# A change to a kernel

A Trainium2 kernel in raw Bass. Each change is traced through the code before it is run; then its result is given, and at the end why.

## The inputs

The reference program's inputs, by name, type and shape:

~~~text
x: float32 [64, 128, 128]
adj: float32 [64, 128, 128]
L0_gnn_att_w: float32 [256]
L0_gnn_att_b: float32 []
L1_gnn_W1: float32 [256, 128]
L1_gnn_b1: float32 [128]
L1_gnn_W2: float32 [128, 128]
L1_gnn_b2: float32 [128]
L1_gnn_gamma: float32 [128]
L1_gnn_beta: float32 [128]
~~~

## The kernel

This version passes the check below. Parts that the changes do not touch are left out, as marked.

~~~python
from contextlib import ExitStack
import concourse.bass as bass
from concourse import mybir
NB = 64
N = 128
D = 128
GB = 4
NG = NB // GB
W = GB * N
CH = 4
T = CH * 128
TILES = GB + 1
# ... lines 13 to 20 left out
ROW_STEPS, COL_STEPS, DENSE_ROW_STEPS = 28, 14, 8
# ... lines 22 to 31 left out
GROUP_STEPS = """loaded adj_loaded adjt_loaded xt_loaded xm2 lr sqx x2 x2m lpn pn pcl at1 at2 xcol lrc rowsb rowst_ps rowst d2 bj_ps
lg bjs esig esigc lse den nm denc lnn lnd ls lsc uu ucl l1 l2 qe q2e w0 dl w1 wt mm sw xmp sqm sws uqm lun un zz ez
ga tx hh bns bna vare lv rs x1s x1a x1t_ps x1t scan degs dega off offc mid rank vt bsq bdiff bad
held bc bm rbm rpn xmr mmr run th dec rd newton
fin1 fin2 fin3 fbns fbna fvare flv frs fout stored rows frows cols""".split()
# ... lines 37 to 39 left out
def two_graph_layers(nc, x_n, x_t, adj_n, adj_t, att_w, att_b, W1, b1, W2, b2, gamma, beta,
                     c_f32, c_fp16, c_sel, out, groups=NG):
    with ExitStack() as ctx:
        def sb(name, shape, dt=F32):
            return ctx.enter_context(nc.sbuf_tensor(name, shape, dt))
        sem = {n: ctx.enter_context(nc.semaphore(f"s_{n}"))
                                 for n in GROUP_STEPS + ["e_" + b for b in BATCH_STEPS] + ONCE_STEPS
                                 + ["dense_" + d for d in DENSE_STEPS]
                                 }
# ... lines 49 to 89 left out
        sqx, bjs, esig, lse, den, nm, lnn, lnd, ls, uw, ucl, l1, l2, qe, q2e, w0, dl, w1, wt = (
            sb(n, [128, W]) for n in "sqx bjs esig lse den nm lnn lnd ls uw ucl l1 l2 qe q2e w0 dl w1 wt".split())
# ... lines 92 to 107 left out
        lrs = sb("lrs", [128, 2 * GB])
        sws = sb("sws", [128, 2 * GB])
# ... lines 110 to 113 left out
        offc = sb("offc", [128, GB])
# ... lines 115 to 142 left out
        g_adj, g_adjt, g_rows, g_out = adjs[:, 0:128], adjt[:, 0:128], sqx[:, 0:128], fo[:, 0:128]
        g_ss, g_lv, g_r, g_w, g_deg, g_var, g_lv2, g_rs = (fbns[:, k:k + 1] for k in range(8))
        g_tiny = dict(vare=g_var, rs=g_rs, ra=fbns[:, 8:9], rb=fbns[:, 9:10], rsn=fbns[:, 10:11])
        g_bns, g_mv = bns[:, 0:6], mv[:, 0:2]
        banks = [ctx.enter_context(nc.psum_tensor(f"bank{k}", [128, 512], F32)) for k in range(8)]
        vg_ps, h_ps, y_ps = (b[:, :] for b in banks[0:3])
        o_ps, ie_ps, off_ps = banks[3][:, 0:128], banks[3][:, 128:128 + CH], banks[3][:, 136:136 + GB]
        lg_ps = banks[4][:, :]
        d2_ps = banks[5][:, :]
        m_ps = banks[7][:, :]
        tab_ps = [banks[4][:, :], banks[7][:, :]]
        bj_ps = banks[6][:, :]
        lr_ps, rt_ps, sw_ps = banks[6][:, 0:8], banks[6][:, 64:128].bitcast(BF16), banks[6][:, 128:136]
        def grp(t, g, width=W):
            return t[:, bass.ds(g * width, width)]
        def bt(t, b, width=128):
            return t[:, bass.ds(b * width, width)]
        def cut(u):
            return slice(128 * u, 128 * (u + 1))
        def wide(a):
            return a.rearrange("p (b n) -> p b n", b=GB)
        def spread(col):
            return col.unsqueeze(2).to_broadcast([128, GB, 128])
        def settle(eng):
            eng.wait_ge(sem["ones"], 2)
# ... lines 168 to 186 left out
        def reuse(g, k):
            if first(g) and k < 3:
                return None
            return TILES * g + k - (5, 3, 3, 2, 2)[k] + 1
        def first(g):
            return isinstance(g, int) and g == 0
# ... lines 193 to 203 left out
        def _(sp):
# ... lines 205 to 224 left out
            def load_x(g):
                if not first(g):
                    sp.wait_ge(sem["d2"], g)
                    sp.wait_ge(sem["lr"], g)
# ... lines 229 to 253 left out
        def _(pool):
            tt = nc.gpsimd.tensor_tensor
            ones_c = ones_f[:, 0:GB]
            cols, rows = Chain(pool, sem["cols"], COL_STEPS), Chain(pool, sem["rows"], ROW_STEPS)
# ... lines 258 to 264 left out
            def rank_edges(g):
                settle(pool)
                pool.wait_ge(sem["scan"], g + 1)
                pool.wait_ge(sem["offc"], g + 1)
                if not first(g):
                    pool.wait_ge(sem["vt"], g)
                tt(wide(rank[:, :]), wide(scan[:, :]), spread(offc[:, :]), ALU.add).then_inc(sem["rank"], 1)
# ... lines 272 to 274 left out
            def weights(g):
# ... lines 276 to 291 left out
            def hold(g):
# ... lines 293 to 295 left out
                pool.wait_ge(sem["cols"], COL_STEPS * g + COL_STEPS)
# ... lines 297 to 300 left out
            def cols_1(g):
                cols.start(g)
# ... lines 303 to 308 left out
                cols(tt(vv[:, BB, :], c["bc"], ones_c, ALU.mult), wait=False)
                cols(tt(vv[:, X2, :], c["x2"], ones_c, ALU.mult), wait=False)
# ... lines 311 to 314 left out
                cols(tt(c["hbm"], c["bm"], half_c[:, :], ALU.mult))
                cols(tt(c["be"], c["hbm"], c["bc"], ALU.mult), wait=False)
            def cols_2(g):
                pool.wait_ge(sem["at1"], g + 1)
                pool.wait_ge(sem["at2"], g + 1)
                cols(tt(c["dat"], c["at1"], c["at2"], ALU.subtract))
                pool.wait_ge(sem["rpn"], g + 1)
                cols(tt(c["fac0"], c["dat"], c["rpn"], ALU.mult))
                cols(tt(c["fac"], c["fac0"], half_c[:, :], ALU.mult))
                pool.wait_ge(sem["lrc"], g + 1)
                cols(tt(vv[:, RR, :], lrs[:, 1:2 * GB:2], c["fac"], ALU.mult), wait=False)
                cols(tt(c["lcol"], lrs[:, 0:2 * GB:2], c["fac"], ALU.mult))
                cols(tt(vv[:, LL, :], c["lcol"], attb[:, :].to_broadcast([128, GB]), ALU.add))
            def split_rows(g):
# ... lines 329 to 331 left out
                cols(tt(rowsb[:, 0:ROWS], vals[:, :], ones_r, ALU.mult))
                cols(tt(q1[:, :], vals[:, :], rowsb[:, 0:ROWS], ALU.subtract))
                cols(tt(rowsb[:, ROWS:2 * ROWS], q1[:, :], ones_r, ALU.mult))
                cols(tt(q2[:, :], q1[:, :], rowsb[:, ROWS:2 * ROWS], ALU.subtract))
                tt(rowsb[:, 2 * ROWS:3 * ROWS], q2[:, :], ones_r, ALU.mult).then_inc(sem["rowsb"], 1)
                pool.wait_ge(sem["rowsb"], g + 1)
                cols.end()
            def rows_1(g):
                rows.start(g)
                pool.wait_ge(sem["held"], g + 1)
                pool.wait_ge(sem["sws"], g + 1)
                rows(tt(c["c1"], sws[:, 0:2 * GB:2], sws[:, 1:2 * GB:2], ALU.add))
# ... lines 344 to 392 left out
            def finish(g):
# ... lines 394 to 402 left out
                pool.wait_ge(sem["e_osb"], GB * g + GB)
# ... lines 404 to 408 left out
            def body(a, b, e, f):
# ... lines 410 to 413 left out
                    cols_2(a)
                    split_rows(a)
                if b is not None:
                    rows_1(b)
                    rows_2(b)
                    rows_3(b)
                    rows_4(b)
                    h_part(b)
# ... lines 422 to 431 stand in the diff
        @block.scalar
        def _(act):
            fn = nc.scalar.activation
            nc.scalar.preload_act_table_set("natural_log_exp_and_others")
            act.wait_ge(sem["const"], 16 * 11)
            act.wait_ge(sem["ones"], 1)
            fn(selb[:, :], self_, ACT.Copy).then_inc(sem["selb"], 1)
            fn(identb[:, :], ident, ACT.Copy).then_inc(sem["selb"], 1)
            fn(colb[:, :], col_i1, ACT.Copy).then_inc(sem["selb"], 1)
            def l0_x(g):
                act.wait_ge(sem["xt_loaded"], 16 * g + 16)
                if not first(g):
                    act.wait_ge(sem["d2"], g)
                fn(xm2[:, :], xts[:, :], ACT.Copy, scale=-2.0).then_inc(sem["xm2"], 1)
                settle(act)
                act.wait_ge(sem["loaded"], 16 * g + 16)
                if not first(g):
                    act.wait_ge(sem["x2"], g)
                fn(sqx[:, :], grp(x_all, g), ACT.Square).then_inc(sem["sqx"], 1)
            def l0_lr(g):
                act.wait_ge(sem["lr"], g + 1)
                if not first(g):
                    act.wait_ge(sem["cols"], COL_STEPS * g)
                fn(lrs[:, :], lr_ps, ACT.Copy).then_inc(sem["lrc"], 1)
            def l0_norm(g):
                act.wait_ge(sem["x2m"], g + 1)
                fn(c["lpn"], c["x2m"], ACT.Ln).then_inc(sem["lpn"], 1)
                act.wait_ge(sem["lpn"], g + 1)
                fn(c["pn"], c["lpn"], ACT.Exp, scale=0.5).then_inc(sem["pn"], 1)
            def l0_atanh(g):
                act.wait_ge(sem["pcl"], g + 1)
                fn(c["at1"], c["pcl"], ACT.Ln, bias=one1[:, :]).then_inc(sem["at1"], 1)
                fn(c["at2"], c["pcl"], ACT.Ln, bias=one1[:, :], scale=-1.0).then_inc(sem["at2"], 1)
            def l0_rows(g):
                act.wait_ge(sem["rowst_ps"], g + 1)
# ... lines 467 to 470 left out
                fn(rowst[:, :], rt_ps[0:PARTS * ROWS, :], ACT.Copy).then_inc(sem["rowst"], 1)
            def l0_bc(g):
                act.wait_ge(sem["bj_ps"], g + 1)
                if not first(g):
                    act.wait_ge(sem["den"], g)
                fn(bjs[:, :], bj_ps, ACT.Copy).then_inc(sem["bjs"], 1)
# ... lines 477 to 481 left out
            def l0_lse(g):
                act.wait_ge(sem["esigc"], g + 1)
                if not first(g):
                    act.wait_ge(sem["q2e"], g)
                fn(lse[:, :], esig[:, :], ACT.Ln, bias=one1[:, :]).then_inc(sem["lse"], 1)
            def l0_logs(g):
                act.wait_ge(sem["nm"], g + 1)
                fn(lnn[:, :], nm[:, :], ACT.Ln).then_inc(sem["lnn"], 1)
                act.wait_ge(sem["denc"], g + 1)
                fn(lnd[:, :], den[:, :], ACT.Ln).then_inc(sem["lnd"], 1)
# ... lines 492 to 500 left out
            def l0_w0(g):
                act.wait_ge(sem["q2e"], g + 1)
                if not first(g):
                    act.wait_ge(sem["wt"], g)
                fn(w0[:, :], q2e[:, :], ACT.Exp, scale=-1.0).then_inc(sem["w0"], 1)
            def l0_m(g):
                act.wait_ge(sem["sw"], g + 1)
                if not first(g):
                    act.wait_ge(sem["rows"], ROW_STEPS * g - ROW_STEPS + 1)
                fn(sws[:, :], sw_ps, ACT.Copy).then_inc(sem["sws"], 1)
                act.wait_ge(sem["xmp"], g + 1)
                if not first(g):
                    act.wait_ge(sem["mmr"], g)
                fn(sqm[:, :], m_ps, ACT.Square).then_inc(sem["sqm"], 1)
            def l0_un(g):
                act.wait_ge(sem["uqm"], g + 1)
                fn(c["lun"], c["uqm"], ACT.Ln).then_inc(sem["lun"], 1)
                act.wait_ge(sem["lun"], g + 1)
                fn(c["un"], c["lun"], ACT.Exp, scale=0.5).then_inc(sem["un"], 1)
            def l0_ez(g):
                act.wait_ge(sem["zz"], g + 1)
                fn(c["ez"], c["zz"], ACT.Exp, scale=2.0).then_inc(sem["ez"], 1)
# ... lines 523 to 527 left out
            def l0_x1t(g):
# ... lines 529 to 531 left out
                fn(x1t[:, :], lg_ps, ACT.Copy).then_inc(sem["x1t"], 1)
# ... lines 533 to 536 left out
            def split0(g, half):
                act.wait_ge(sem["e_tab"], 2 * g + half + 1)
                if not first(g):
                    act.wait_ge(sem["e_hps"], TILES * g)
                fn(tb[:, 2 * half:2 * half + 2, 0, :], tab_ps[half].rearrange("p (b k) -> p b k", b=2),
                   ACT.Copy).then_inc(sem["e_t0"], 1)
            def split1(g, half):
                act.wait_ge(sem["e_r1"], 2 * g + half + 1)
                fn(tb[:, 2 * half:2 * half + 2, 1, :], r1[:, half, :].rearrange("p (b k) -> p b k", b=2),
                   ACT.Copy).then_inc(sem["e_t1"], 1)
            def distance(g, k):
                q = TILES * g + k
# ... lines 549 to 560 left out
            def relu(g, k):
                q = TILES * g + k
                act.wait_ge(sem["e_hps"], q + 1)
                if not (first(g) and k == 0):
                    act.wait_ge(sem["e_yps"], q)
                fn(ht[:, :], h_ps, ACT.Relu, bias=b1c[:, :]).then_inc(sem["e_ht"], 1)
            def keep_y(g, k):
                q, s = TILES * g + k, slot(k)
                act.wait_ge(sem["e_yps"], q + 1)
                if reuse(g, k) is not None:
                    act.wait_ge(sem["e_ops"], GB * g if k == 0 else GB * g + k - 2)
                    act.wait_ge(sem["e_lnv"], reuse(g, k))
                fn(z[:, s, :], y_ps, ACT.Copy).then_inc(sem["e_z"], 1)
                if not (first(g) and k == 0):
                    act.wait_ge(sem["e_ss"], q)
                for n in range(CH):
                    last = fn(sq[:, cut(n)], y_ps[:, cut(n)], ACT.Square, accum_out=ss[:, s, n:n + 1])
                last.then_inc(sem["e_ss"], 1)
            def inv_std(g, k):
                q, s = TILES * g + k, slot(k)
                act.wait_ge(sem["e_ss"], q + 1)
                fn(lnv[:, s, :], ss[:, s, :], ACT.Ln, scale=1.0 / D, bias=eps1[:, :]).then_inc(sem["e_lnv"], 1)
                act.wait_ge(sem["e_lnv"], q + 1)
                if reuse(g, k) is not None:
                    act.wait_ge(sem["e_sit"], reuse(g, k))
                fn(rstd[:, s, :], lnv[:, s, :], ACT.Exp, scale=-0.5).then_inc(sem["e_rstd"], 1)
            def finish(g):
                act.wait_ge(sem["fvare"], g + 1)
                fn(f["lv"], f["vare"], ACT.Ln).then_inc(sem["flv"], 1)
                act.wait_ge(sem["flv"], g + 1)
                fn(f["rs"], f["lv"], ACT.Exp, scale=-0.5).then_inc(sem["frs"], 1)
            def store(g):
                act.wait_ge(sem["fout"], g + 1)
                act.dma_start(grp(out, g), fo[:, :]).then_inc(sem["stored"], 16)
# ... lines 595 to 673 stand in the diff
                with act.Fori(0, NB) as b:
                    act.wait_ge(sem["dense_loaded"], 32 * b + 32)
                    fn(g_x1, bt(x1_all, b), ACT.Copy).then_inc(sem["dense_x1"], 1)
                    act.wait_ge(sem["dense_x1t_ps"], b + 1)
                    fn(g_x1t, lg_ps[:, 0:128], ACT.Copy).then_inc(sem["dense_x1t"], 1)
                    act.wait_ge(sem["dense_hps"], b + 1)
                    fn(g_hi, h_ps[:, 0:128], ACT.Identity, bias=b1c[:, :]).then_inc(sem["dense_hidden_ready"], 1)
                    fn(g_hj, h_ps[:, 128:256], ACT.Copy).then_inc(sem["dense_hidden_ready"], 1)
                    with act.Fori(0, N) as i:
# ... lines 683 to 691 left out
                        fn(g_o[:, bass.ds(i, 1)], o_ps[:, 0:1], ACT.Copy).then_inc(sem["dense_hidden_ready"], 1)
# ... lines 693 to 698 left out
        def _(dve):
            v = nc.vector
            tt, ts, stt = v.tensor_tensor, v.tensor_scalar, v.scalar_tensor_tensor
# ... lines 702 to 711 left out
            ts(w2s[:, :], w2s[:, :], -1.0 / D, None, ALU.mult).then_inc(sem["w2sum"], 1)
            dve.wait_ge(sem["b2c"], 1)
            ts(b2s[:, :], b2s[:, :], -1.0 / D, None, ALU.mult).then_inc(sem["b2c"], 1)
            dve.wait_ge(sem["w2sum"], 2)
            ts(w2c[:, :], w2[:, :], w2s[:, :], None, ALU.add).then_inc(sem["w2c"], 1)
            dve.wait_ge(sem["b2c"], 2)
            ts(b2c[:, :], b2b[:, :], b2s[:, :], None, ALU.add).then_inc(sem["b2c"], 1)
# ... lines 719 to 722 left out
            setup(ts(b2p[:, 0, :], b2c[:, :], 1.0, None, ALU.mult))
            setup(tt(b2r[:, :], b2c[:, :], b2p[:, 0, :], ALU.subtract))
            setup(ts(b2p[:, 1, :], b2r[:, :], 1.0, None, ALU.mult))
            setup(tt(b2p[:, 2, :], b2r[:, :], b2p[:, 1, :], ALU.subtract))
            setup(ts(b2k[:, :], b2p[:, 0, :], ident[:, 0:1], None, ALU.mult))
# ... lines 728 to 731 left out
            def x_sq(g):
                dve.wait_ge(sem["sqx"], g + 1)
                if not first(g):
                    dve.wait_ge(sem["held"], g)
                    dve.wait_ge(sem["cols"], COL_STEPS * g)
                v.tensor_reduce(c["x2"], wide(sqx[:, :]), AX_X, ALU.add).then_inc(sem["x2"], 1)
                dve.wait_ge(sem["x2"], g + 1)
                ts(c["x2m"], c["x2"], MIN_NORM, None, ALU.max).then_inc(sem["x2m"], 1)
                ts(c["bc"], c["x2"], -1.0, 1.0, ALU.mult, ALU.add).then_inc(sem["bc"], 1)
                dve.wait_ge(sem["bc"], g + 1)
                if not first(g):
                    dve.wait_ge(sem["rbm"], g)
                ts(c["bm"], c["bc"], MIN_NORM, None, ALU.max).then_inc(sem["bm"], 1)
            def reciprocals(g):
                dve.wait_ge(sem["bm"], g + 1)
                v.reciprocal(c["rbm"], c["bm"]).then_inc(sem["rbm"], 1)
                dve.wait_ge(sem["pn"], g + 1)
                ts(c["pcl"], c["pn"], CLIP, None, ALU.min).then_inc(sem["pcl"], 1)
                v.reciprocal(c["rpn"], c["pn"]).then_inc(sem["rpn"], 1)
            def clip_esig(g):
                dve.wait_ge(sem["esig"], g + 1)
                ts(esig[:, :], esig[:, :], SIG_MAX, None, ALU.min).then_inc(sem["esigc"], 1)
            def pairs_a(g):
                dve.wait_ge(sem["d2"], g + 1)
                if not first(g):
                    dve.wait_ge(sem["lnn"], g)
                    dve.wait_ge(sem["lnd"], g)
                ts(nm[:, :], d2_ps, TINY, None, ALU.max).then_inc(sem["nm"], 1)
                dve.wait_ge(sem["bjs"], g + 1)
                for u in range(GB):
                    last = stt(den[:, cut(u)], bjs[:, cut(u)], c["bc"][:, u:u + 1], d2_ps[:, cut(u)], ALU.mult, ALU.add)
                last.then_inc(sem["den"], 1)
                dve.wait_ge(sem["den"], g + 1)
                ts(den[:, :], den[:, :], MIN_NORM, None, ALU.max).then_inc(sem["denc"], 1)
            def pairs_b(g):
# ... lines 767 to 770 left out
                ts(ls[:, :], ls[:, :], LOG_MIN_NORM, None, ALU.max).then_inc(sem["lsc"], 1)
# ... lines 772 to 775 left out
            def clip_u(g):
# ... lines 777 to 780 left out
                ts(ucl[:, :], uw[:, :], CLIP, None, ALU.min).then_inc(sem["ucl"], 1)
            def dot_x(g):
                dve.wait_ge(sem["mm"], g + 1)
                tt(xmp[:, :], m_ps, grp(x_all, g), ALU.mult).then_inc(sem["xmp"], 1)
                dve.wait_ge(sem["xmp"], g + 1)
                if not first(g):
                    dve.wait_ge(sem["rows"], ROW_STEPS * g)
                v.tensor_reduce(c["xmr"], wide(xmp[:, :]), AX_X, ALU.add).then_inc(sem["xmr"], 1)
            def dot_m(g):
                dve.wait_ge(sem["sqm"], g + 1)
                v.tensor_reduce(c["mmr"], wide(sqm[:, :]), AX_X, ALU.add).then_inc(sem["mmr"], 1)
            def clip_uq(g):
                dve.wait_ge(sem["rows"], ROW_STEPS * g + UQ_STEP)
                ts(c["uqm"], c["uq"], MIN_NORM, None, ALU.max).then_inc(sem["uqm"], 1)
            def recip_un(g):
                dve.wait_ge(sem["un"], g + 1)
                v.reciprocal(c["run"], c["un"]).then_inc(sem["run"], 1)
            def tanh(g):
                dve.wait_ge(sem["ez"], g + 1)
                ts(c["e1"], c["ez"], 1.0, None, ALU.add).then_inc(sem["th"], 1)
                dve.wait_ge(sem["th"], 3 * g + 1)
                v.reciprocal(c["re"], c["e1"]).then_inc(sem["th"], 1)
                dve.wait_ge(sem["th"], 3 * g + 2)
                ts(c["th"], c["re"], -2.0, 1.0, ALU.mult, ALU.add).then_inc(sem["th"], 1)
            def recip_de(g):
                dve.wait_ge(sem["rows"], ROW_STEPS * g + DE_STEP)
                ts(c["dec"], c["de"], MIN_NORM, None, ALU.max).then_inc(sem["dec"], 1)
                dve.wait_ge(sem["dec"], g + 1)
                v.reciprocal(c["rd"], c["dec"]).then_inc(sem["rd"], 1)
# ... lines 810 to 814 left out
            def norm0_a(g):
# ... lines 816 to 830 left out
                ts(c["vare"], mv[:, 1:2 * GB:2], LN_EPS, None, ALU.add).then_inc(sem["vare"], 1)
            def norm0_b(g):
                rows.start(g)
                dve.wait_ge(sem["rs"], g + 1)
                newton(c, rows)
                if not first(g):
                    dve.wait_ge(sem["x1t_ps"], g)
                    dve.wait_ge(sem["x1a"], g)
                for u in range(GB):
                    last = ts(x1s[:, cut(u)], hh[:, cut(u)], mv[:, 2 * u:2 * u + 1], c["rsn"][:, u:u + 1],
                              ALU.subtract, ALU.mult)
                last.then_inc(sem["x1s"], 1)
            def ranks_a(g):
# ... lines 844 to 850 left out
                ts(c["dg"], scan[:, 127:W:128], 1.0, None, ALU.mult).then_inc(sem["degs"], 1)
                dve.wait_ge(sem["degs"], g + 1)
                ts(bt(deg_all, g, GB), c["dg"], 1.0, None, ALU.mult).then_inc(sem["dega"], 1)
                ts(bt(half_all, g, GB), c["dg"], 0.5, -0.5, ALU.mult, ALU.add).then_inc(sem["dega"], 1)
            def ranks_b(g):
                dve.wait_ge(sem["off"], g + 1)
                if not first(g):
                    dve.wait_ge(sem["rank"], g)
                    dve.wait_ge(sem["mid"], g)
                ts(offc[:, :], off_ps, 1.0, None, ALU.mult).then_inc(sem["offc"], 1)
                dve.wait_ge(sem["offc"], g + 1)
                dve.wait_ge(sem["dega"], 2 * g + 2)
                tt(bt(mid_all, g, GB), offc[:, :], bt(half_all, g, GB), ALU.add).then_inc(sem["mid"], 1)
            def split_r1(g, half):
                dve.wait_ge(sem["e_t0"], 2 * g + half + 1)
                if not first(g):
                    dve.wait_ge(sem["e_t1"], 2 * g)
                    dve.wait_ge(sem["e_t2b"], 2 * g)
                tt(r1[:, half, :].rearrange("p (b k) -> p b k", b=2), tab_ps[half].rearrange("p (b k) -> p b k", b=2),
                   tb[:, 2 * half:2 * half + 2, 0, :], ALU.subtract).then_inc(sem["e_r1"], 1)
# ... lines 871 to 874 left out
            def row_hot(g, k):
                q, s = TILES * g + k, slot(k)
# ... lines 877 to 880 left out
                if k == 0:
                    for u in range(GB):
                        last = ts(si[:, s, cut(u)], absd[:, cut(u)], bt(half_all, GB * g + u, 1), None, ALU.is_le)
                else:
                    last = ts(si[:, s, :], absd[:, :], bt(half_all, GB * g + k - 1, 1), None, ALU.is_le)
                last.then_inc(sem["e_si"], 1)
            def col_hot(g, k):
                q, s = TILES * g + k, slot(k)
                dve.wait_ge(sem["e_vg"], q + 1)
                if reuse(g, k) is not None:
                    dve.wait_ge(sem["e_hps"], reuse(g, k))
                tt(sj[:, s, :], vg_ps, rank_tail if k == 0 else rank_main, ALU.is_equal).then_inc(sem["e_sj"], 1)
            def ie_copy(g, k):
                q, s = TILES * g + k, slot(k)
# ... lines 895 to 897 left out
                ts(ies[:, s, :], ie_ps, 1.0, None, ALU.mult).then_inc(sem["e_ies"], 1)
            def row_hot_t(g, k):
                q, s = TILES * g + k, slot(k)
                dve.wait_ge(sem["e_rstd"], q + 1)
                dve.wait_ge(sem["e_ies"], q + 1)
                if reuse(g, k) is not None:
                    dve.wait_ge(sem["e_ops"], GB * g if k == 0 else GB * g + k - 1 - (0, 2, 2, 2, 2)[k] + 1)
                for n in range(CH):
                    last = ts(sit[:, s, cut(n)], iota_i1, ies[:, s, n:n + 1], rstd[:, s, n:n + 1],
                              ALU.is_equal, ALU.mult)
                last.then_inc(sem["e_sit"], 1)
            def gamma_out(g, u):
                dve.wait_ge(sem["e_ops"], GB * g + u + 1)
                if not first(g):
                    dve.wait_ge(sem["fin2"], g)
                tt(osb[:, cut(u)], o_ps, gab[:, :], ALU.mult).then_inc(sem["e_osb"], 1)
            def finish_a(g):
# ... lines 915 to 924 left out
                ts(f["vare"], fmv[:, 1:2 * GB:2], LN_EPS, None, ALU.add).then_inc(sem["fvare"], 1)
            def finish_b(g):
                frows.start(g)
                dve.wait_ge(sem["frs"], g + 1)
                newton(f, frows)
                if not first(g):
                    dve.wait_ge(sem["stored"], 16 * g)
                for u in range(GB):
                    last = ts(fo[:, cut(u)], fin1[:, cut(u)], fmv[:, 2 * u:2 * u + 1], f["rsn"][:, u:u + 1],
# ... lines 934 to 1014 stand in the diff
            dve.wait_ge(sem["nall"], 2)
            ts(okn[:, 0:GB * groups], y_ps[:, 0:GB * groups], float(CAP), None, ALU.is_le).then_inc(sem["okn"], 1)
            ts(fl[:, 1:2], y_ps[:, 128:129], 0.0, None, ALU.is_le).then_inc(sem["okn"], 1)
            dve.wait_ge(sem["okn"], 2)
            v.tensor_reduce(fl[:, 2:3], okn[:, 0:GB * groups], AX_X, ALU.min).then_inc(sem["okn"], 1)
            dve.wait_ge(sem["okn"], 3)
            tt(fl[:, 3:4], fl[:, 1:2], fl[:, 2:3], ALU.mult).then_inc(sem["flagf"], 1)
            dve.wait_ge(sem["flagf"], 1)
            dve.wait_ge(sem["e_osb"], GB * groups)
            ts(flagi[:, :], fl[:, 3:4], -1.0, 1.0, ALU.mult, ALU.add).then_inc(sem["flag"], 1)
            def dense():
                drows = Chain(dve, sem["dense_rows"], DENSE_ROW_STEPS)
                with dve.Fori(0, NB) as b:
                    with dve.Fori(0, N) as i:
# ... lines 1029 to 1031 left out
                        ts(g_h, g_hj, g_hi[:, bass.ds(i, 1)], 0.0, ALU.add, ALU.max).then_inc(sem["dense_h"], 1)
# ... lines 1033 to 1049 left out
                    ts(g_var, g_mv[:, 1:2], LN_EPS, None, ALU.add).then_inc(sem["dense_var"], 1)
                    dve.wait_ge(sem["dense_rs"], b + 1)
                    newton(g_tiny, drows)
                    dve.wait_ge(sem["dense_stored"], 16 * b + 16)
                    ts(g_out, g_rows, g_mv[:, 0:1], g_tiny["rsn"], ALU.subtract, ALU.mult).then_inc(sem["dense_out"], 1)
            where_dense(dve, dense)
        @block.tensor
        def _(pe):
            mm = nc.tensor.matmul
            pe.wait_ge(sem["const"], 16 * 11)
            pe.wait_ge(sem["selb"], 3)
            pe.wait_ge(sem["w2c"], 1)
            pe.wait_ge(sem["b2c"], 10)
            def logits_raw(g):
                pe.wait_ge(sem["xt_loaded"], 16 * g + 16)
                if not first(g):
                    pe.wait_ge(sem["sws"], g)
                for u in range(GB):
                    last = mm(lr_ps[:, 2 * u:2 * u + 2], xts[:, cut(u)], wlr[:, :], start=True, stop=True)
                last.then_inc(sem["lr"], 1)
            def turn_rows(g):
                pe.wait_ge(sem["rowsb"], g + 1)
                pe.wait_ge(sem["lrc"], g + 1)
                nc.tensor.transpose(rt_ps, rowsb[:, :], identb[:, :]).then_inc(sem["rowst_ps"], 1)
            def spread_rows(g):
                pe.wait_ge(sem["rowst"], g + 1)
                for u in range(GB):
                    last = mm(bj_ps[:, cut(u)], selv[:, BB, u, :], rowst[:, :], start=True, stop=True)
                last.then_inc(sem["bj_ps"], 1)
                if not first(g):
                    pe.wait_ge(sem["esig"], g)
                if not (isinstance(g, int) and g < 2):
                    pe.wait_ge(sem["e_r1"], 2 * g - 2)
                for u in range(GB):
                    mm(lg_ps[:, cut(u)], rowst[:, :], selv[:, RR, u, :], start=True, stop=False)
                    last = mm(lg_ps[:, cut(u)], selv[:, LL, u, :], rowst[:, :], start=False, stop=True)
                last.then_inc(sem["lg"], 1)
            def gram(g):
                pe.wait_ge(sem["xm2"], g + 1)
                if not first(g):
                    pe.wait_ge(sem["nm"], g)
                    pe.wait_ge(sem["den"], g)
                for u in range(GB):
                    d2 = d2_ps[:, cut(u)]
                    mm(d2, xts[:, cut(u)], xm2[:, cut(u)], start=True, stop=False)
                    mm(d2, rowst[:, :], selv[:, X2, u, :], start=False, stop=False)
                    last = mm(d2, selv[:, X2, u, :], rowst[:, :], start=False, stop=True)
                last.then_inc(sem["d2"], 1)
            def with_x(g):
# ... lines 1099 to 1101 left out
                pe.wait_ge(sem["bjs"], g + 1)
                pe.wait_ge(sem["xcol"], g + 1)
                for u in range(GB):
                    last = mm(sw_ps[:, 2 * u:2 * u + 2], wt[:, cut(u)], onex2[:, 2 * u:2 * u + 2], start=True, stop=True)
                last.then_inc(sem["sw"], 1)
                for u in range(GB):
                    last = mm(m_ps[:, cut(u)], wt[:, cut(u)], bt(x_all, GB * g + u), start=True, stop=True)
                last.then_inc(sem["mm"], 1)
            def turn_x1(g, a):
                pe.wait_ge(sem["x1s"], g + 1)
                pe.wait_ge(sem["esig"], groups if a is None else a + 1)
                if not first(g):
                    pe.wait_ge(sem["e_r1"], 2 * g)
                for u in range(GB):
                    last = nc.tensor.transpose(lg_ps[:, cut(u)], x1s[:, cut(u)], ident)
                last.then_inc(sem["x1t_ps"], 1)
            def offsets(g, e):
                pe.wait_ge(sem["degs"], g + 1)
                if not first(g):
                    pe.wait_ge(sem["offc"], g)
                if e is not None and not first(e):
                    pe.wait_ge(sem["e_ies"], TILES * e)
                    pe.wait_ge(sem["e_osb"], GB * e)
                mm(off_ps, tri, c["dg"], start=True, stop=True).then_inc(sem["off"], 1)
            def tables(g, half):
                pe.wait_ge(sem["x1t"], g + 1)
                if half == 1:
                    pe.wait_ge(sem["hh"], g + 1)
                for u in range(2):
                    last = mm(tab_ps[half][:, 256 * u:256 * u + 256], x1t[:, cut(2 * half + u)], w1c[:, :], start=True, stop=True)
                last.then_inc(sem["e_tab"], 1)
            def row_ranks(g, k):
                q, s = TILES * g + k, slot(k)
                pe.wait_ge(sem["e_si"], q + 1)
                pe.wait_ge(sem["vt"], g + 1)
# ... lines 1137 to 1144 left out
            def row_numbers(g, k, a):
                q, s = TILES * g + k, slot(k)
                pe.wait_ge(sem["e_si"], q + 1)
                pe.wait_ge(sem["offc"], groups if a is None else a + 1)
                if not (first(g) and k == 0):
                    pe.wait_ge(sem["e_ies"], q)
                if k > 3:
                    pe.wait_ge(sem["e_osb"], GB * g + k - 3)
                elif not first(g):
                    pe.wait_ge(sem["e_osb"], GB * g)
# ... lines 1155 to 1157 left out
            def gather(g, k):
                q, s = TILES * g + k, slot(k)
# ... lines 1160 to 1170 left out
            def second(g, k):
                q = TILES * g + k
                pe.wait_ge(sem["e_ht"], q + 1)
                if not (first(g) and k == 0):
                    pe.wait_ge(sem["e_z"], q)
                    pe.wait_ge(sem["e_ss"], q)
                for n in range(CH):
                    mm(y_ps[:, cut(n)], onesb[:, :], b2k[0:PARTS, :], start=True, stop=False)
                    last = mm(y_ps[:, cut(n)], ht[:, cut(n)], w2c[:, :], start=False, stop=True)
                last.then_inc(sem["e_yps"], 1)
            def add_rows(g, k):
                q, s = TILES * g + k, slot(k)
                pe.wait_ge(sem["e_sit"], q + 1)
                pe.wait_ge(sem["e_z"], q + 1)
                pe.wait_ge(sem["e_ies"], TILES * g + min(k + 2, TILES - 1) + 1)
                if not (first(g) and k == 1):
                    pe.wait_ge(sem["e_osb"], GB * g + k - 1)
                mm(o_ps, sit[:, 0, cut(k - 1)], z[:, 0, cut(k - 1)], start=True, stop=False)
                for n in range(CH):
# ... lines 1190 to 1240 stand in the diff
                if b is not None:
                    row_ranks(b, 0)
                if e is not None:
                    add_rows(e, 4)
            run_groups(pe, body)
            pe.wait_ge(sem["dega"], 2 * groups)
            pe.wait_ge(sem["badr"], 1)
            mm(y_ps[:, 0:GB * groups], ones_f, deg_all[:, 0:GB * groups], start=True, stop=True).then_inc(sem["nall"], 1)
            mm(y_ps[:, 128:129], ones_f, fl[:, 0:1], start=True, stop=True).then_inc(sem["nall"], 1)
# ... lines 1250 to 1305 left out
~~~

## The check

Each version is built for the chip and then run in the instruction-level simulator with its race detector on. The run must end, and the outputs must be finite and agree with the reference within bounds. A version can fail by a data race, a semaphore race, a deadlock, NaN or inf, wrong values, a read of memory that it has not written, or a refusal by the build. The simulator fills memory that was never written with NaN and refuses most reads of bytes that still belong to an earlier tile.

## Change 1, to the kernel above

~~~diff
--- before.py
+++ after.py
@@ -422,10 +422,9 @@
                 if a is not None:
                     rank_edges(a)
                     badness(a)
+                    weights(a)
                 if b is not None:
                     keep_x1(b)
-                if a is not None:
-                    weights(a)
                 if e is not None:
                     finish(e)
             run_groups(pool, body)
@@ -595,79 +594,81 @@
             def body(a, b, e, f):
                 if a is not None:
                     l0_x(a)
-                if b is not None:
-                    l0_m(b)
+                if e is not None:
+                    relu(e, 0)
                 if a is not None:
                     l0_norm(a)
+                if e is not None:
+                    distance(e, 2)
+                if a is not None:
                     l0_lr(a)
-                if e is not None:
-                    relu(e, 0)
-                if a is not None:
                     l0_atanh(a)
-                if e is not None:
-                    distance(e, 2)
-                if b is not None:
-                    l0_un(b)
                 if e is not None:
                     keep_y(e, 0)
                     inv_std(e, 0)
                 if b is not None:
-                    l0_ez(b)
+                    l0_m(b)
+                if e is not None:
+                    relu(e, 1)
                 if a is not None:
                     l0_rows(a)
                 if e is not None:
-                    relu(e, 1)
                     distance(e, 3)
-                if a is not None:
-                    l0_bc(a)
-                if e is not None:
                     keep_y(e, 1)
                     inv_std(e, 1)
+                if b is not None:
+                    l0_un(b)
+                if a is not None:
+                    l0_bc(a)
+                if e is not None:
+                    relu(e, 2)
+                if b is not None:
+                    l0_ez(b)
+                if e is not None:
+                    distance(e, 4)
                 if a is not None:
                     l0_esig(a)
+                if e is not None:
+                    keep_y(e, 2)
+                    inv_std(e, 2)
+                if a is not None:
+                    l0_lse(a)
                 if f is not None:
                     finish(f)
                 if e is not None:
-                    relu(e, 2)
-                    distance(e, 4)
+                    relu(e, 3)
+                if a is not None:
+                    l0_logs(a)
+                if e is not None:
+                    keep_y(e, 3)
+                    inv_std(e, 3)
                 if b is not None:
                     l0_rs(b)
-                if a is not None:
-                    l0_lse(a)
-                if e is not None:
-                    keep_y(e, 2)
-                    inv_std(e, 2)
-                if a is not None:
-                    l0_logs(a)
                 if f is not None:
                     store(f)
-                if e is not None:
-                    relu(e, 3)
                 if a is not None:
                     l0_u(a)
+                if e is not None:
+                    relu(e, 4)
                 if b is not None:
                     l0_x1t(b)
-                if e is not None:
-                    keep_y(e, 3)
-                    inv_std(e, 3)
                 if a is not None:
                     l0_at(a)
                 if e is not None:
-                    relu(e, 4)
+                    keep_y(e, 4)
+                    inv_std(e, 4)
                 if b is not None:
                     split0(b, 0)
                     distance(b, 0)
                     split1(b, 0)
-                if e is not None:
-                    keep_y(e, 4)
-                    inv_std(e, 4)
+                if a is not None:
+                    l0_w0(a)
                 if b is not None:
                     split0(b, 1)
                     distance(b, 1)
                     split1(b, 1)
                 if a is not None:
                     bad(a)
-                    l0_w0(a)
             run_groups(act, body)
             act.wait_ge(sem["stored"], 16 * groups)
             def dense():
@@ -934,81 +935,80 @@
                               ALU.subtract, ALU.mult)
                 last.then_inc(sem["fout"], 1)
             def body(a, b, e, f):
-                if b is not None:
-                    dot_x(b)
                 if a is not None:
                     ranks_a(a)
+                if e is not None:
+                    col_hot(e, 1)
+                if a is not None:
                     x_sq(a)
-                if b is not None:
-                    dot_m(b)
-                if a is not None:
+                if e is not None:
+                    row_hot(e, 2)
+                if a is not None:
+                    ranks_b(a)
                     reciprocals(a)
-                    ranks_b(a)
                 if e is not None:
                     ie_copy(e, 0)
                     ie_copy(e, 1)
-                    col_hot(e, 1)
-                if b is not None:
-                    clip_uq(b)
-                if e is not None:
-                    row_hot(e, 2)
-                if b is not None:
-                    recip_un(b)
-                if f is not None:
-                    finish_a(f)
-                if b is not None:
-                    tanh(b)
+                if b is not None:
+                    dot_x(b)
                 if e is not None:
                     row_hot_t(e, 0)
                     ie_copy(e, 2)
                     col_hot(e, 2)
                     row_hot(e, 3)
-                if a is not None:
-                    clip_esig(a)
-                if b is not None:
-                    recip_de(b)
+                if b is not None:
+                    dot_m(b)
                 if f is not None:
-                    finish_b(f)
+                    finish_a(f)
+                if b is not None:
+                    clip_uq(b)
                 if e is not None:
                     row_hot_t(e, 1)
+                if b is not None:
+                    recip_un(b)
+                    tanh(b)
+                if e is not None:
                     ie_copy(e, 3)
                     col_hot(e, 3)
                     row_hot(e, 4)
-                if b is not None:
-                    norm0_a(b)
-                if a is not None:
-                    pairs_a(a)
+                if f is not None:
+                    finish_b(f)
+                if a is not None:
+                    clip_esig(a)
                 if e is not None:
                     gamma_out(e, 0)
                     row_hot_t(e, 2)
-                if b is not None:
-                    norm0_b(b)
-                if e is not None:
                     ie_copy(e, 4)
                     col_hot(e, 4)
                 if a is not None:
+                    pairs_a(a)
+                if b is not None:
+                    recip_de(b)
+                if a is not None:
                     pairs_b(a)
+                if b is not None:
+                    norm0_a(b)
                 if e is not None:
                     gamma_out(e, 1)
                     row_hot_t(e, 3)
                 if a is not None:
                     clip_u(a)
                 if b is not None:
+                    norm0_b(b)
+                if e is not None:
+                    gamma_out(e, 2)
+                    row_hot_t(e, 4)
+                if b is not None:
                     split_r1(b, 0)
                     split_t2(b, 0)
+                    split_r1(b, 1)
                     row_hot(b, 0)
-                if e is not None:
-                    gamma_out(e, 2)
-                if b is not None:
-                    split_r1(b, 1)
-                if e is not None:
-                    row_hot_t(e, 4)
-                if b is not None:
                     split_t2(b, 1)
+                if e is not None:
+                    gamma_out(e, 3)
+                if b is not None:
                     col_hot(b, 0)
                     row_hot(b, 1)
-                if e is not None:
-                    gamma_out(e, 3)
             run_groups(dve, body)
             dve.wait_ge(sem["bad"], groups)
             v.tensor_reduce(fl[:, 0:1], bad_all[:, 0:groups], AX_X, ALU.add).then_inc(sem["badr"], 1)
@@ -1190,51 +1190,53 @@
                     last = mm(o_ps, sit[:, s, cut(n)], z[:, s, cut(n)], start=False, stop=(n == CH - 1))
                 last.then_inc(sem["e_ops"], 1)
             def body(a, b, e, f):
-                if b is not None:
-                    with_x(b)
-                if a is not None:
-                    logits_raw(a)
-                    offsets(a, e)
                 if e is not None:
                     gather(e, 0)
                     row_ranks(e, 1)
+                if a is not None:
+                    offsets(a, e)
+                if e is not None:
                     row_numbers(e, 0, a)
+                    second(e, 0)
+                if b is not None:
+                    with_x(b)
+                if e is not None:
                     row_numbers(e, 1, a)
-                    second(e, 0)
-                if a is not None:
-                    turn_rows(a)
+                if a is not None:
+                    logits_raw(a)
                 if e is not None:
                     gather(e, 1)
                     row_ranks(e, 2)
                     row_numbers(e, 2, a)
                 if a is not None:
+                    turn_rows(a)
+                if e is not None:
+                    second(e, 1)
+                if a is not None:
                     spread_rows(a)
-                if e is not None:
-                    second(e, 1)
-                if a is not None:
-                    gram(a)
                 if e is not None:
                     gather(e, 2)
                     row_ranks(e, 3)
                     row_numbers(e, 3, a)
+                if a is not None:
+                    gram(a)
+                if e is not None:
                     second(e, 2)
                     add_rows(e, 1)
                 if e is not None:
                     gather(e, 3)
                     row_ranks(e, 4)
                     row_numbers(e, 4, a)
-                if b is not None:
-                    turn_x1(b, a)
-                if e is not None:
                     second(e, 3)
                     add_rows(e, 2)
                 if e is not None:
                     gather(e, 4)
                 if b is not None:
+                    turn_x1(b, a)
+                if e is not None:
+                    second(e, 4)
+                if b is not None:
                     tables(b, 0)
-                if e is not None:
-                    second(e, 4)
-                if b is not None:
                     tables(b, 1)
                 if e is not None:
                     add_rows(e, 3)
~~~

### Trace

1. The hunks, in order.
- Pool: `weights(a)` moves before `keep_x1(b)`. It touches `w0`, `dl`, `w1` and `wt`.
- Scalar: `relu(e,0)` now follows `l0_x(a)`. `l0_m(b)`, which writes `sws`, `sqm` and reads banks 6 and 7, drops below `l0_lr(a)`, `l0_atanh(a)`, `keep_y(e,0)` and `inv_std(e,0)`. `l0_un`, `l0_ez`, `l0_lse`, `l0_logs`, `keep_y` and `inv_std` shift, and `l0_w0(a)` goes before `bad(a)`.
- Vector: `dot_x(b)` and `dot_m(b)` drop below `ranks_a`, `x_sq`, `ranks_b` and `reciprocals`. `pairs_a`, `recip_de`, `norm0_a`, `norm0_b`, `split_r1` and the `gamma_out` calls shift.
- Tensor: `gather(e,0)` now leads, `offsets(a,e)` follows, and `with_x(b)` comes after `second(e,0)`. `logits_raw(a)` comes after `row_numbers(e,1,a)`. `turn_rows`, `gram` and `turn_x1` move later.
No new operand, shape or buffer appears. Only order changes.

2. Which group does `b` hold when `a` is g? `run_groups` is left out, but the old order fixes it. The old Tensor body ran `with_x(b)` before `spread_rows(a)`, and `with_x` waits `bjs >= b+1`, which needs `spread_rows(b)`. So b is below a. `logits_raw(a)` waits `sws >= g`, and only `l0_m` increments `sws`, once per group. Were b = a-2 or earlier, group g-1's increment would belong to a later body and the old kernel would have stopped. Hence b = a-1.

3. First trip, a=0, b, e and f None. Tensor: `offsets(0)` waits `degs >= 1` from `ranks_a(0)`, then `logits_raw(0)` skips its `sws` wait because `first(g)` holds, and `lr` becomes 1. Scalar: `l0_x(0)`, then `l0_norm(0)` waits `x2m >= 1` from `x_sq(0)`, then `l0_lr(0)` waits `lr >= 1`, which is met. Vector's `ranks_b(0)` waits `off >= 1`, posted by `offsets(0)`, before `reciprocals(0)`. This trip's later a-only pieces keep their relative order, apart from `l0_w0(0)` before `bad(0)`; the printed waits give no stop here.

4. Second trip, a=1, b=0. Does the move of `l0_m(b)` keep its partners satisfied? `l0_lr(1)` opens with `act.wait_ge(sem["lr"], g + 1)`, so it needs `lr >= 2`. The second increment is the one at the end of `logits_raw(1)`. That function is guarded by `if not first(g): pe.wait_ge(sem["sws"], g)`, so it needs `sws >= 1`.

5. Who raises `sws` to 1? `fn(sws[:, :], sw_ps, ACT.Copy).then_inc(sem["sws"], 1)` inside `l0_m(0)`. In the first trip `b` was None, so the count entering the second trip is 0. In the new Scalar body the order is `l0_x(1)`, `l0_norm(1)`, `l0_lr(1)`, `l0_atanh(1)`, `l0_m(0)`. The wait for `lr >= 2` stands in front of the only instruction that can allow `lr` to reach 2.

6. Could Scalar pass the blocked wait? The waits belong to the one Scalar instruction stream, and the Trainium skill's PSUM page calls the ScalarE queue strict FIFO. `l0_m(0)` is later in program order, so it does not run. The old order put `l0_m(b)` before `l0_norm(a)` and `l0_lr(a)`, which opened this loop.

7. Could `first(g)` remove the guard for a=1? It is true only for integer 0; a loop variable or integer 1 both keep the wait. `with_x(0)` stands ahead of `logits_raw(1)` on Tensor, but it raises only `sw` and `mm`, neither of which stands in for `sws`. The dependency therefore closes: `lr`=2 needs `sws`=1, which needs Scalar past `lr`=2.

8. Does the cycle hold for a middle trip, a=8, b=7? `l0_lr(8)` needs `lr >= 9`, `logits_raw(8)` needs `sws >= 8`, and `l0_m(7)` supplies it later on Scalar. It is the same loop, though the run would never get so far. In the drain trips a is None and the loop is absent.

9. The remaining places, briefly. `sw_ps` at bank 6 columns 128:136 and `lr_ps` at 0:8 are in one bank; `logits_raw` keeps the `sws` wait that orders it after the copy, so that pair is guarded by the very wait that blocks. `x_sq(1)` waits `held >= 1` and `cols >= 14`, both from Pool work on group 0. `bjs` is waited in `with_x(0)`, so bank 6's columns are not overwritten before the `bj_ps` copy. For Pool's `weights(a)` against `keep_x1(b)`, the deciding lines are left out; nothing rests on them.

10. Weighing. The riskiest move is `l0_m(b)` below `l0_lr(a)`. It gives a cycle between Scalar and Tensor in the second trip, on every schedule. No earlier race appears in the printed lines of the first trip. The forecast is that the run stops with Scalar waiting on `lr` and Tensor on `sws`.

Verdict before the run: it deadlocks (chance of passing: 2 in 100).

### Result

The version deadlocked.

~~~text
DeadlockException: Deadlock detected!
simulate(): machine quiescent with 28 timeline(s) still parked — deadlock:
  core 0 I-1076: parked on SemWait { wait: SyncWait { sync_type: semaphore, id: 105, ant_name: Some("s_lr"), wait_mode: sem_ge_imm, wait_value: Some(2), wait_reg: None }, receive_overhead_ns: 4 }
  core 0 I-2246: parked on SemWait { wait: SyncWait { sync_type: semaphore, id: 146, ant_name: Some("s_sqm"), wait_mode: sem_ge_imm, wait_value: Some(1), wait_reg: None }, receive_overhead_ns: 7 }
  core 0 I-246: parked on SemWait { wait: SyncWait { sync_type: semaphore, id: 112, ant_name: Some("s_at1"), wait_mode: sem_ge_imm, wait_value: Some(2), wait_reg: None }, receive_overhead_ns: 8 }
  core 0 I-3677: parked on SemWait { wait: SyncWait { sync_type: semaphore, id: 147, ant_name: Some("s_sws"), wait_mode: sem_ge_imm, wait_value: Some(1), wait_reg: None }, receive_overhead_ns: 29 }
[cut]
~~~

## Trying a fix

Steps 4 to 7 found it: I-1076 is `l0_lr(1)` at `s_lr` 2, I-3677 `logits_raw(1)` at `s_sws` 1. `l0_m(b)` must precede `l0_lr(a)` but follow `l0_norm(a)`, which `dot_x(b)` needs. Likewise `finish_b(f)` awaits `frs` behind `l0_lse(a)`, which awaits the later `clip_esig(a)`; swap those.

~~~diff
--- before.py
+++ after.py
@@ -601,4 +601,6 @@
                 if e is not None:
                     distance(e, 2)
+                if b is not None:
+                    l0_m(b)
                 if a is not None:
                     l0_lr(a)
@@ -607,7 +609,4 @@
                     keep_y(e, 0)
                     inv_std(e, 0)
-                if b is not None:
-                    l0_m(b)
-                if e is not None:
                     relu(e, 1)
                 if a is not None:
@@ -972,8 +971,8 @@
                     col_hot(e, 3)
                     row_hot(e, 4)
+                if a is not None:
+                    clip_esig(a)
                 if f is not None:
                     finish_b(f)
-                if a is not None:
-                    clip_esig(a)
                 if e is not None:
                     gamma_out(e, 0)
~~~

`l0_m(b)` now has `relu(e, 0)`, `l0_norm(a)` and `distance(e, 2)` before it, so Tensor reaches `with_x(b)` and Vector reaches `dot_x(b)`. Its `sws` increment then frees `logits_raw(a)`. The clip comes before `finish_b(f)`, which frees `l0_lse(a)` and `finish(f)`. No count or buffer changes. The remaining risk is a wait in the left-out lines, likely in `distance`, `gather` or `hold`, or a race that the early stop hid. Chance of passing: 77 in 100.

The patched version passed the check.

The pass confirms the two-part patch in the simulator; it was not run on a chip. It cures the fault but gives up the late place of `l0_m(b)` behind `inv_std(e, 0)`. `dot_x(b)` needs `l0_norm(a)` only through program order: `reciprocals(a)`, ahead of it on Vector, waits `pn`. The "must" holds only while `logits_raw` waits `sws`. The swap was not run alone; by the printed waits, moving `finish(f)` before `l0_lse(a)` would also open the second cycle.

## Why change 1 failed

The deciding rule comes from the code: a wait cannot be met by an increment that lies behind it on the same engine, or that another engine can reach only after such an increment. The original kernel has the same waits but ran `l0_m(b)` before `l0_lr(a)`, and `finish(f)` before `l0_lse(a)`. The message's other two values follow: `s_sqm` at 1 is likely `dot_m(0)`, and `s_at1` at 2 is likely `cols_2(1)`. A chip would hang too (not run). The Trainium skill's hang page names unsatisfiable semaphore waits as a cause.

The trace in hindsight. The forecast was right. Steps 4 and 5 decided it, and the two values that they give, 2 and 1, are those in the message. Step 2 inferred b = a-1 from the earlier order because `run_groups` is left out; the parked values fit it. Step 1's list of what Pool's `weights(a)` touches rests on a body that is left out, and the verdict does not use it. Step 9's claim that `held` comes from Pool work on group 0 rests on the partly left-out body of `hold` and its unprinted call. The result bears out that both waits were met: Vector likely stood past `x_sq(1)`. Step 9's bank 6 guard is still there in the patched version, which keeps the `sws` wait and moves its increment earlier. The trace did not name the second cycle, between `finish_b(f)` and `clip_esig(a)`. The printed waits close it in any trip that holds both a and f; the run stopped in the second trip and did not show it.

To carry over. When a pipelined body is reordered so that stages of two groups change places, in either direction, follow each wait that now stands earlier through the other engines' guards and their program order. Check that none of them needs an increment now placed later on the waiting engine. After finding one such cycle, go on to the other pairs of groups, since the first stop hides the later ones.
